# A change to a kernel

A Trainium2 kernel in raw Bass. Each change is traced through the code before it is run; then its result is given, and at the end why.

## The inputs

From the reference program:

~~~python
kernel_name = 'mk_cond_seq_d1_seqx_r2_1c16f7'
~~~

The reference program's inputs, by name, type and shape:

~~~text
x: float32 [16, 512, 512]
condB_gatescore: float32 [16]
L0_cond_Wq: float32 [512, 512]
L0_cond_bq: float32 [512]
L0_cond_Wk: float32 [512, 512]
L0_cond_bk: float32 [512]
L0_cond_Wv: float32 [512, 512]
L0_cond_bv: float32 [512]
L0_cond_Wo: float32 [512, 512]
L0_cond_bo: float32 [512]
L0_cond_W1: float32 [512, 2048]
L0_cond_b1: float32 [2048]
L0_cond_W2: float32 [2048, 512]
L0_cond_b2: float32 [512]
L0_cond_gamma1: float32 [512]
L0_cond_beta1: float32 [512]
L0_cond_gamma2: float32 [512]
L0_cond_beta2: float32 [512]
~~~

## The kernel

This version passes the check below. Parts that the changes do not touch are left out, as marked.

~~~python
from contextlib import ExitStack
import concourse.bass as bass
from concourse import mybir
ALU = mybir.AluOpType
ACT = mybir.ActivationFunctionType
AX_X = mybir.AxisListType.X
F32 = mybir.dt.float32
F16 = mybir.dt.float16
BF16 = mybir.dt.bfloat16
P = 128
T, C, NH, FF = 512, 512, 16, 2048
DH = C // NH
TT = T // P
DK = C // P
FJ = FF // P
# ... lines 16 to 26 left out
NG = len(GROUPS)
FIRST = [min(g for g, x in enumerate(GROUPS) if x[0] == qt) for qt in range(TT)]
LAST = [max(g for g, x in enumerate(GROUPS) if x[0] == qt) for qt in range(TT)]
PART_HEADS = [(0, 6), (6, 12), (12, 16)]
VP = len(PART_HEADS)
VW = 2 * DH + 2
PART_OF = {h: part for part, (a, b) in enumerate(PART_HEADS) for h in range(a, b)}
PART_LAST = {(qt, part): max(g for g, x in enumerate(GROUPS) if x[0] == qt and x[1] < PART_HEADS[part][1])
             for qt in range(TT) for part in range(VP)}
# ... lines 36 to 40 left out
FEED_USES = [u for j in sorted(FEED_AT) for u in FEED_AT[j]]
STEP_USES = {s: S(25 + s) for s in range(3, 19)}
STEP_USES.update({1: S(24, 25), 2: S(26, 27), 20: [("G", 3)]})
STEP_USES[5].append(("G", 2))
USES = FEED_USES + [u for s in sorted(STEP_USES) for u in STEP_USES[s]]
NU = len(USES)
assert sorted(USES) == sorted([("S", g) for g in range(NG)] + [("G", qt) for qt in range(TT)])
def feed_uses(j):
    n = sum(len(FEED_AT.get(k, ())) for k in range(j))
    return range(n, n + len(FEED_AT.get(j, ())))
GUARD_AT = {s: u[1] for s, us in STEP_USES.items() for u in us if u[0] == "G"}
STEPS = NG + 3
TAIL_CTX, TAIL_W, TAIL_ROWS, TAIL_H2 = 6, 7, 8, 10
F_MMS, W_MMS = 3 * FJ, 3 * DK
QUOTA = [4] * 7 + [5] * 4 + [6, 5] * 5 + [5] * 9 + [4] * 5 + [5] * 12
assert sum(QUOTA) == TT * F_MMS + (TT - 1) * W_MMS and len(QUOTA) == STEPS
EARLY, UNIT_MMS, UNIT_STEP, UNIT_QUOTA = 6, 3 * DK, 22, 3
# ... lines 58 to 66 stand in the diff
assert sum(map(len, FILLERS)) == len(_units) + len(_jobs) and not STEP_USES.get(UNIT_STEP)
def step_of(kind, t):
    return max(s for s in range(STEPS) if any(x[:2] == (kind, t) for x in FILLERS[s]))
# ... lines 70 to 94 stand in the diff
SQUARE_1 = {8: 0, 11: 1}
STAT_1 = 12
SPLIT_1 = {STAT_1 + 2 + n: k for n, k in enumerate(QUARTERS)}
SQUARE_2 = {21 + n: k for n, k in enumerate(QUARTERS)}
# ... lines 99 to 110 stand in the diff
    return 16 * (TT // 2 * i + t // 2 + 1)
def build(nc, x, gate, wq, bq, wk, bk, wv, bv, wo, bo, w1, b1, w2, b2, gamma1, beta1, gamma2, beta2, out):
    B = x.shape[0]
    x_rows = x.rearrange("b (t p) c -> b t p c", p=P)
    out_rows = out.rearrange("b (t p) c -> b t p c", p=P)
# ... lines 116 to 119 left out
    with ExitStack() as ctx:
        def sb(name, shape, dt=F32):
            return ctx.enter_context(nc.sbuf_tensor(name, shape, dt))
        def bank(name):
            return ctx.enter_context(nc.psum_tensor(name, [P, 512], F32))
        def sem(name):
            return ctx.enter_context(nc.semaphore(name))
        w_hi = sb("w_hi", [P, 4, DK, C], F16)
        w_lo = sb("w_lo", [P, 4, DK, C], F16)
        w1_hi, w1_lo = sb("w1_hi", [P, DK, FF], F16), sb("w1_lo", [P, DK, FF], F16)
        w2_hi, w2_lo = sb("w2_hi", [P, FJ, C], F16), sb("w2_lo", [P, FJ, C], F16)
        g_all = sb("g_all", [P, 2, FJ, T], F16)
# ... lines 132 to 134 left out
        qk_later = g_all[:, :, :, 0:T // 2].rearrange("p s (m d c) t -> p m s d c t", m=2, d=DK)
        w_stage = g_all[:].rearrange("p a j t -> p (a j t)").bitcast(F32)
        w1_stage = w_stage.rearrange("p (k n) -> p k n", k=DK)
        w2_stage = w_stage.rearrange("p (j c) -> p j c", j=FJ)
        stacks = sb("stacks", [P, 2, HPT, DK, T], F16)
        qkvo_stage = stacks[:].rearrange("p m j d t -> p (m j d t)").bitcast(F32).rearrange(
# ... lines 141 to 147 stand in the diff
        probs = sb("probs", [P, 3, 512])
        pt_hi, pt_lo = sb("pt_hi", [P, 3, 512], F16), sb("pt_lo", [P, 2, 512], F16)
        ctx_rows = sb("ctx_rows", [P, C])
# ... lines 151 to 164 stand in the diff
        max_cols, max_rows = sb("max_cols", [P, 2, NH], F16), sb("max_rows", [2 * NH, P], F16)
        st6, mv = sb("st6", [P, 2, 6]), sb("mv", [P, 2, 2])
        gates, gates_f = sb("gates", [P, B]), sb("gates_f", [P, B])
        small = sb("small", [P, 16])
        gate_now, gate_before = small[:, 0:1], small[:, 1:2]
        gam1, bet1 = sb("gam1", [P, DK]), sb("bet1", [P, DK])
# ... lines 171 to 177 stand in the diff
        sq_b, stat, pw = setup[:, 32:48], setup[:, 48:54], setup[:, 54:60]
        scale = sb("scale", [P, 6])
        veps, rstd, c_eps, pad = small[:, 2:4], small[:, 4:6], small[:, 6:7], small[:, 7:8]
        c_half = sb("c_half", [P, 6])
        gs = sb("gs", [P, 4, DK])
        exp_scale, log_p = small[:, 8:9], small[:, 9:10]
        co, cf, inv_s1, prod = small[:, 10:11], small[:, 11:12], small[:, 12:13], small[:, 13:16]
        score_ps = [bank("score0"), bank("score1")]
# ... lines 186 to 192 stand in the diff
        w2_in = [sem("w2_in0"), sem("w2_in1")]
        late_in = sem("late_in")
        consts_made = sem("consts_made")
        squared = sem("squared")
        biased = sem("biased")
        half_read = sem("half_read")
        stat_part = sem("stat_part")
        summed = sem("summed")
        stat_ready, powered = sem("stat_ready"), sem("powered")
        scaled = sem("scaled")
        chain = sem("chain")
        high_split, low_split = sem("high_split"), sem("low_split")
        bv_ready, bo_filled = sem("bv_ready"), sem("bo_filled")
        x_in = [sem("x_in0"), sem("x_in1")]
        res_in = [sem("res_in0"), sem("res_in1")]
        row_aux, row_stats = sem("row_aux"), sem("row_stats")
        row_veps, row_rstd = sem("row_veps"), sem("row_rstd")
# ... lines 210 to 215 stand in the diff
        scored, maxed = sem("scored"), sem("maxed")
        max_high, max_split, guarded, guard_set = sem("max_high"), sem("max_split"), sem("guarded"), sem("guard_set")
        exp_done, selected, used = sem("exp_done"), sem("selected"), sem("used")
        ctx_copied, ctx_aux, ctx_ready = sem("ctx_copied"), sem("ctx_aux"), sem("ctx_ready")
        wo_filled, att_ready = sem("wo_filled"), sem("att_ready")
        x1_ready, attb_ready, base_ready = sem("x1_ready"), sem("attb_ready"), sem("base_ready")
        gate_set = sem("gate_set")
        f1_filled, gelu_done, g_high, g_low = sem("f1_filled"), sem("gelu_done"), sem("g_high"), sem("g_low")
# ... lines 224 to 233 stand in the diff
            return ps[:].rearrange("p (c t) -> p c t", c=2)
        def heads_of(ps):
            return ps[:].rearrange("p (h d) -> p h d", h=NH)
        def value_part(i, qt, part):
            n, (a, b) = VP * (TT * i + qt) + part, PART_HEADS[part]
            return n, slice(a, b), value_ps[n % 2][:, 0:VW * (b - a)].rearrange("p (h m) -> p h m", m=VW)
        block = ctx.enter_context(nc.Block())
        STACK_DMAS = 2 * PARTS * HPT
        GUARD_DMAS = 2
        QKV = 3 * DK
        SPLITS = 3 * DK + 1
        @block.sync
        def _(sp):
            def stack_parts(i, m):
                if i == 0:
                    sp.wait_ge(low_split, SPLITS if m else 2 * DK)
                    if m == 1:
                        sp.wait_ge(bo_filled, 1)
                elif m == 0:
                    sp.wait_ge(p_filled, NG * i)
                sp.wait_ge(qkv_low, QKV * i + DK * (m + 1))
                for part, kind in enumerate(((0, 0, 1), (0, 1, 0))[m]):
                    for j in range(HPT):
                        sp.dma_start(stacks[DH * part:DH * (part + 1), m, j].rearrange("p d (c t) -> p d c t", c=2),
                                     qk_parts(i)[DH * j:DH * (j + 1), m, kind]).then_inc(stacked, 16)
            def load_x(i, t):
                sp.wait_ge(zrow_low, z_count(i, t - 2))
                sp.dma_start(xn[:, t % 2], x_rows[min(i + 1, B - 1), t]).then_inc(x_in[t % 2], 16)
            def z_turn(i, t):
# ... lines 263 to 271 stand in the diff
                    row = GUARD_ROW + part
                    sp.dma_start(stacks[row:row + 1, 0, :, :, qt * P:(qt + 1) * P].rearrange("r j d t -> r (j d) t"),
                                 max_rows[NH * part:NH * (part + 1), :]).then_inc(guarded, 16)
            def rows_out(i, t):
                store_out(i - 1, t)
                sp.dma_start(base[:, t], x_rows[i, t]).then_inc(res_in[t % 2], 16)
            def steps(i, first=False):
# ... lines 279 to 284 left out
                if i + 1 < B:
# ... lines 286 to 288 left out
                if i + 1 < B:
                    load_x(i + 1, 1)
                for s in range(STEPS):
                    if s in GUARD_AT:
# ... lines 293 to 298 stand in the diff
                        sp.wait_ge(low_split, SPLITS + DK // 2 * (2 - half))
                        rows = slice(FJ // 2 * half, FJ // 2 * (half + 1))
                        sp.dma_start(w2_stage[:, rows], w2_rows[:, rows]).then_inc(w2_in[half], 16)
            def iteration(i):
# ... lines 303 to 307 left out
            for tile, v in ((bet1, beta1), (gam1, gamma1)):
                sp.dma_start(tile[:], column(v), allow_slow_non_contiguous=True).then_inc(cols_in, 16)
            for m, w in enumerate((wq, wk, wv, wo)):
                sp.dma_start(qkvo_stage[:, m], w.rearrange("(k p) c -> p k c", p=P)).then_inc(w_in[m], 16)
            w1_rows, w2_rows = w1.rearrange("(k p) n -> p k n", p=P), w2.rearrange("(j p) c -> p j c", p=P)
            sp.wait_ge(late_in, 16 * LATE)
            sp.dma_start(w1_stage[:, DK // 2:], w1_rows[:, DK // 2:]).then_inc(w1_in[1], 16)
            stack_parts(0, 0)
            stack_parts(0, 1)
            for t in range(2):
                sp.wait_ge(side_filled, t + 3)
                sp.dma_start(xn[:, t], x_rows[1, t]).then_inc(x_in[t], 16)
            sp.wait_ge(stacked, 16 * STACK_DMAS)
            sp.dma_start(w1_stage[:, 0:DK // 2], w1_rows[:, 0:DK // 2]).then_inc(w1_in[0], 16)
# ... lines 322 to 327 left out
            sp.wait_ge(stored, 16 * (TT * B + 1))
        @block.gpsimd
        def _(pool):
            pool.memset(c_half[:], -0.5).then_inc(consts_made, 1)
            pool.memset(c_eps, EPS).then_inc(consts_made, 1)
            pool.memset(ones, 1.0).then_inc(consts_made, 1)
# ... lines 334 to 356 left out
            def residual_bias(i, t):
                pool.wait_ge(x1_ready, TT * i + t + 1)
                pool.tensor_tensor(att[:], att[:], b2_row[:], ALU.add).then_inc(attb_ready, 1)
            def residual(i, t, first):
                pool.wait_ge(att_ready, TT * i + t + 1)
                if not first:
                    pool.wait_ge(res_in[t % 2], 16 * (TT // 2 * (i - 1) + t // 2 + 1))
                pool.tensor_tensor(x1[:], base[:, t], att[:], ALU.add).then_inc(x1_ready, 1)
            def split_max(i, qt):
                n = TT * i + qt
                row = rmax[:, qt % 2].rearrange("p j d -> p (j d)")
                pool.wait_ge(maxed, NU * i + USES.index(("S", LAST[qt])) + 1)
                if n:
                    pool.wait_ge(max_split, n)
                pool.tensor_scalar(neg_max[:], row, -1.0 / GUARD_SCALE, None, ALU.mult).then_inc(max_high, 1)
                pool.tensor_scalar(max_cols[:, 0], row, -1.0 / GUARD_SCALE, None, ALU.mult).then_inc(max_high, 1)
                pool.wait_ge(max_high, 2 * n + 2)
                pool.tensor_tensor(max_cols[:, 1], neg_max[:], max_cols[:, 0], ALU.subtract).then_inc(max_split, 1)
# ... lines 375 to 385 left out
            def attention(i, first):
# ... lines 387 to 399 left out
                for s in range(STEPS):
# ... lines 401 to 409 left out
                    if s - 1 in W_EVAC:
                        residual(i, W_EVAC[s - 1], first)
                    if s - 2 in W_EVAC:
                        residual_bias(i, W_EVAC[s - 2])
                    if s in STATS_AT:
                        inverse_std(n + ROW_ORDER.index(STATS_AT[s]) + 1, int(STATS_AT[s][0] == "h2"))
# ... lines 416 to 423 left out
            for i in range(1, B):
                attention(i, False)
                tail(i + 1)
        @block.scalar
# ... lines 428 to 434 stand in the diff
                    act.wait_ge(z_turned[t % 2], z_turns(i, t - 2))
# ... lines 436 to 441 stand in the diff
                    for t in (TT - 2, TT - 1):
                        act.wait_ge(z_turned[t % 2], z_turns(i, t))
                act.wait_ge(selected, NG * i + g + 1)
                if NG * i + g >= 3:
                    act.wait_ge(used, NG * i + g - 2)
                act.activation(pt_hi[:, g % 3, 0:width], probs[:, g % 3, 0:width], ACT.Copy).then_inc(p_high, 1)
            def high_of(kind, n, ps):
                dst = z_hi if kind == "z" else h2_hi
                act.activation(dst[:, :, n * P:(n + 1) * P], ps[:].rearrange("p (k t) -> p k t", k=DK), ACT.Copy).then_inc(side_high, 1)
            def unit_high(i, j):
                m, n = j // DK, j % DK
                act.wait_ge(qkv_filled, QKV * i + j + 1)
# ... lines 454 to 456 left out
                else:
                    act.activation(v_hi[:, n], heads_of(unit_ps(i, j)), ACT.Copy).then_inc(qkv_high, 1)
            def project(i, first):
                for j in range(0 if first else EARLY, QKV):
                    unit_high(i, j)
                    if j == TAIL_CTX and not first:
                        high(i, ("ctx", TT - 1))
# ... lines 464 to 472 left out
            def feed_1(f, last_item=False):
                for j in range(FJ):
                    if j in Z_TURN and not last_item:
                        z_rows_high(f + 1, Z_TURN[j])
                    act.wait_ge(f1_filled, FJ * f + j + 1)
                    if j >= 2:
                        act.wait_ge(g_low, FJ * f + j - 1)
                    act.activation(probs[:, j % 2], hidden_bank(j)[:], ACT.Gelu, bias=b_1[:, j:j + 1],
                                   scale=inv_s1).then_inc(gelu_done, 1)
            def exps(i, g, first):
                width = GROUPS[g][2] * (GROUPS[g][0] + 1) * P
                act.wait_ge(p_filled, NG * i + g + 1)
                if g < 2 and not first:
                    act.wait_ge(g_low, FJ * i - 1 + g)
# ... lines 487 to 502 left out
            def split_high(m, k):
                if m == 3:
                    act.activation(w_hi[:, 3], qkvo_stage[:, 3], ACT.Copy,
                                   scale=scale[:, 3:4]).then_inc(high_split, 1)
                    return
                act.activation(w_hi[:, m, k], qkvo_stage[:, m, k], ACT.Copy,
                               scale=gs[:, m, k:k + 1]).then_inc(high_split, 1)
            def item_0_rows(tiles):
                for t in tiles:
                    act.wait_ge(side_filled, t + 1)
                    high_of("z", t, trans_ps[t % 2])
            def context_copy(i, qt, part):
# ... lines 515 to 521 stand in the diff
                for s in range(STEPS):
                    if s < NG:
                        exps(i, s, first)
                    if 1 <= s <= NG:
# ... lines 526 to 533 stand in the diff
                        if s in SQUARE_1:
                            act.wait_ge(w1_in[0], 16)
                            square_1(SQUARE_1[s])
                        if s in SPLIT_1:
                            k = SPLIT_1[s]
                            act.wait_ge(scaled, 3)
                            act.activation(w1_hi[:, k], w1_stage[:, k], ACT.Copy,
# ... lines 541 to 546 left out
                        if s in SPLIT_2:
                            k = SPLIT_2[s]
                            act.wait_ge(scaled, 4)
                            act.activation(w2_hi[:, 4 * k:4 * k + 4], w2_stage[:, 4 * k:4 * k + 4], ACT.Copy,
                                           scale=scale[:, 5:6]).then_inc(high_split, 1)
                context_copy(i, TT - 1, VP - 1)
            x_tiles = x_rows[0].rearrange("t p c -> p t c")
            for t in range(0, TT, 2):
                act.dma_start(base[:, t:t + 2], x_tiles[:, t:t + 2]).then_inc(x_first[t // 2], 16)
# ... lines 556 to 588 left out
        def _(pe):
# ... lines 590 to 593 left out
            def scores_t(i, g, first):
# ... lines 595 to 601 left out
                if g == 0:
                    pe.wait_ge(side_low, side(i, ("h2", TT - 1)) + 1 if i else TT)
                if g == 1 and not first:
                    pe.wait_ge(gelu_done, FJ * i)
# ... lines 606 to 614 left out
            def side_turn(i, job, ps):
                kind, n = job
                if kind == "ctx":
                    pe.wait_ge(ctx_ready, VP * (TT * (i - (n == TT - 1)) + n + 1))
                    rows = ctx_rows[:]
                else:
                    pe.wait_ge(h2_ready, TT * (i - (n == TT - 1)) + n + 1)
                    rows = x1[:]
                turn(ps, [rows[:, k * P:(k + 1) * P] for k in range(DK)], side_filled)
# ... lines 624 to 632 left out
            def unit_mm(i, j, step):
                m, n = j // DK, j % DK
                ps = unit_ps(i, j)
                if step == 0:
                    if j == 0:
# ... lines 638 to 640 left out
                        else:
                            pe.wait_ge(side_low, TT)
                    if i == 0 and n == 0:
                        pe.wait_ge(low_split, DK * (m + 1))
                    if j >= 2:
                        pe.wait_ge(qkv_low, QKV * i + j - 1)
# ... lines 647 to 649 left out
                ws, zs = ((w_hi, z_hi), (w_hi, z_lo), (w_lo, z_hi))[part]
                if m < 2:
                    a, b = ws[:, m, k, n * P:(n + 1) * P], zs[:, k]
                else:
                    a, b = zs[:, k, n * P:(n + 1) * P], ws[:, m, k]
                mm = pe.matmul(ps[:], a, b, start=(step == 0), stop=(step == UNIT_MMS - 1))
                if step == UNIT_MMS - 1:
                    mm.then_inc(qkv_filled, 1)
            def project(i, first):
                for j in range(0 if first else EARLY, QKV):
# ... lines 660 to 663 left out
                    if first and j == DK:
                        pe.wait_ge(late_in, 16 * LATE)
                        pe.wait_ge(w1_in[1], 16)
                        beta_2(score_ps[0], range(FJ), QUARTERS[:2]).then_inc(biased, 1)
            def ahead(i, j, first):
                for u in feed_uses(j):
# ... lines 670 to 683 stand in the diff
                        for n, (ws, hs) in enumerate(((w1_hi, h2_hi), (w1_hi, h2_lo), (w1_lo, h2_hi))):
                            last = pe.matmul(ps[:], ws[:, k, j * P:(j + 1) * P], hs[:, k],
                                             start=(k == 0 and n == 0), stop=(k == DK - 1 and n == 2))
                    last.then_inc(f1_filled, 1)
            def feed_2(f, t, n):
                if n == 0 and t == 0:
# ... lines 690 to 707 stand in the diff
                if n == W_MMS - 1:
                    mm.then_inc(wo_filled, 1)
# ... lines 710 to 716 stand in the diff
                        feed_2(i - 1, t, n)
            def score_use(i, u, first):
                kind, g = USES[u]
                ps = score_ps[u % 2]
                if u == 0:
                    pe.wait_ge(stacked, 16 * STACK_DMAS * (i + 1))
                if u < 2:
                    pe.wait_ge(qkv_low, QKV * (i + 1) - 1 + u)
                if NU * i + u >= 2:
                    pe.wait_ge(maxed, NU * i + u - 1)
                if kind == "G":
# ... lines 728 to 748 left out
            def values(i, g, first):
                qt, h0, heads = GROUPS[g]
                pe.wait_ge(p_low, NG * i + g + 1)
                for a in range(heads):
# ... lines 753 to 755 left out
                    if h == 0 and n >= 2:
                        pe.wait_ge(ctx_ready, n - 1)
# ... lines 758 to 765 left out
            def ff_setup(s):
                if s in BETA_AT:
                    if s == min(BETA_AT):
                        pe.wait_ge(w1_in[0], 16)
                        pe.wait_ge(qkv_low, QKV)
                    last = beta_2(ff_ps, BETA_AT[s], QUARTERS[2:])
                    if s == max(BETA_AT):
                        last.then_inc(biased, 1)
                if s in (STAT_1 + 1, STAT_2 + 1):
                    k = 4 if s == STAT_1 + 1 else 5
                    pe.wait_ge(stat_part, k - 2)
                    pe.matmul(ff_ps[:, k:k + 1], ones, stat[:, k:k + 1], start=True, stop=True,
                              skip_group_check=True).then_inc(summed, 1)
            def attention(i, first):
                if first:
                    pe.wait_ge(half_read, 1)
                    for j in range(FJ):
                        ahead(i, j, first)
                u = len(FEED_USES)
                for s in range(STEPS):
                    jobs = FILLERS[s]
                    half = (len(jobs) + 1) // 2
                    for _ in STEP_USES.get(s, ()):
                        score_use(i, u, first)
                        u += 1
# ... lines 791 to 804 stand in the diff
                    if first:
                        ff_setup(s)
            pe.wait_ge(consts_made, CONSTS)
            def beta_2(ps, tiles, quarters):
# ... lines 809 to 813 left out
            def item_0_rows(tiles):
                for t in tiles:
                    pe.wait_ge(z_ready, t + 1)
                    if t >= 2:
                        pe.wait_ge(side_low, t - 1)
                    turn(trans_ps[t % 2], [xn[:, t % 2, k * P:(k + 1) * P] for k in range(DK)], side_filled)
# ... lines 820 to 832 left out
            pe.matmul(value_ps[1][:, 0:4], ones, stat[:, 0:4], start=True, stop=True).then_inc(summed, 1)
# ... lines 834 to 844 left out
            for i in range(1, B):
# ... lines 846 to 848 left out
            for j in range(QKV):
                tail_step(B, j)
            feed_1(B - 1, last_item=True)
            for t in range(TT):
                for n in range(F_MMS):
                    feed_2(B - 1, t, n)
        @block.vector
        def _(dve):
# ... lines 857 to 861 left out
            def low_of(kind, n, ps):
                hi, lo = (z_hi, z_lo) if kind == "z" else (h2_hi, h2_lo)
                cols = slice(n * P, (n + 1) * P)
                dve.tensor_tensor(lo[:, :, cols], ps[:].rearrange("p (k t) -> p k t", k=DK),
# ... lines 866 to 872 stand in the diff
                if NG * i + g >= 2:
                    dve.wait_ge(used, NG * i + g - 1)
                dve.tensor_tensor(pt_lo[:, g % 2, 0:width], probs[:, g % 3, 0:width],
                                  pt_hi[:, g % 3, 0:width], ALU.subtract).then_inc(p_low, 1)
            def tail_step(i, j):
                if j == TAIL_CTX:
                    low(i, ("ctx", TT - 1))
                if j == TAIL_W:
                    attention_rows(i - 1, TT - 1, trans_ps[1])
                if j == TAIL_ROWS:
                    dve.wait_ge(x1_ready, TT * i)
                    row_statistics(TT + 2 * TT * i, 1, x1[:])
                if j == TAIL_ROWS + 1:
                    base_rows(i - 1, TT - 1)
                    norm(TT + 2 * TT * i, 1, x1[:], x1[:], h2_ready)
                if j == TAIL_H2:
                    low(i, ("h2", TT - 1))
            def row_statistics(n, which, rows):
                dve.bn_stats(st6[:, which], rows).then_inc(row_aux, 1)
# ... lines 892 to 894 left out
            def norm(n, which, dst, rows, ready):
                dve.wait_ge(row_rstd, n)
                dve.tensor_scalar(dst, rows, mv[:, which, 0:1], rstd[:, which:which + 1], ALU.subtract,
                                  ALU.mult).then_inc(ready, 1)
            def unit_low(i, j):
                m, n = j // DK, j % DK
                dve.wait_ge(qkv_high, QKV * i + j + 1)
                if m < 2:
                    dve.scalar_tensor_tensor(qk_parts(i)[:, m, 1, n], halves(unit_ps(i, j)), bs_qk[:, m, n:n + 1],
                                             qk_parts(i)[:, m, 0, n], ALU.add, ALU.subtract).then_inc(qkv_low, 1)
                else:
                    dve.tensor_tensor(v_lo[:, n], heads_of(unit_ps(i, j)), v_hi[:, n],
                                      ALU.subtract).then_inc(qkv_low, 1)
            def project(i, first):
                for j in range(0 if first else EARLY, QKV):
# ... lines 910 to 917 left out
                    if first and j == DK + 2:
# ... lines 919 to 921 left out
                        dve.tensor_tensor(b_1[:], b_1[:], score_ps[0][:, 0:FJ], ALU.add).then_inc(half_read, 1)
            def split_low(m, k):
                dve.wait_ge(high_split, m * DK + k + 1)
                if m == 3:
                    dve.scalar_tensor_tensor(w_lo[:, 3], qkvo_stage[:, 3], scale[:, 3:4], w_hi[:, 3], ALU.mult,
                                             ALU.subtract).then_inc(low_split, 1)
                    return
                dve.scalar_tensor_tensor(w_lo[:, m, k], qkvo_stage[:, m, k], gs[:, m, k:k + 1], w_hi[:, m, k],
                                         ALU.mult, ALU.subtract).then_inc(low_split, 1)
            def hidden_parts(f, j, last_item):
                dve.wait_ge(gelu_done, FJ * f + j + 1)
                if j == 0 and not last_item:
                    dve.wait_ge(stacked, 16 * STACK_DMAS * (f + 2))
                dve.tensor_scalar(g_hi[:, j], probs[:, j % 2], scale[:, 4:5], None,
                                  ALU.mult).then_inc(g_high, 1)
                dve.wait_ge(g_high, FJ * f + j + 1)
                dve.scalar_tensor_tensor(g_lo[:, j], probs[:, j % 2], scale[:, 4:5], g_hi[:, j],
                                         ALU.mult, ALU.subtract).then_inc(g_low, 1)
# ... lines 940 to 959 left out
            def z_low(i, j):
                if j in Z_TURN:
                    t = Z_TURN[j]
                    dve.wait_ge(zrow_high, z_count(i, t))
                    dve.tensor_tensor(z_parts(t)[:, 1], xn[:, t % 2], z_parts(t)[:, 0], ALU.subtract).then_inc(zrow_low, 1)
            def score_read(i, u):
                kind, g = USES[u]
# ... lines 967 to 975 left out
                if heads == 1:
                    row = score_ps[u % 2][:, 0:width]
                    dve.tensor_tensor_reduce(row, row, mask_wide[:, T - width:T], 1.0, LOWEST, ALU.add, ALU.max,
# ... lines 979 to 982 left out
            def context(i, qt, part):
                n, heads, ps = value_part(i, qt, part)
                rows = ctx_rows[:].rearrange("p (h d) -> p h d", h=NH)[:, heads]
                dve.wait_ge(ctx_copied, n + 1)
                dve.reciprocal(rsums[:, heads], ps[:, :, DH]).then_inc(ctx_aux, 1)
                dve.tensor_tensor(rows, rows, ps[:, :, 0:DH], ALU.add).then_inc(ctx_aux, 1)
                dve.wait_ge(ctx_aux, 2 * n + 2)
                dve.tensor_tensor(rows, rows, rsums[:, heads].unsqueeze(2).to_broadcast(list(rows.shape)),
# ... lines 991 to 996 stand in the diff
                dve.wait_ge(attb_ready, TT * i + t + 1)
                dve.scalar_tensor_tensor(base[:, t], att[:], gate_now, base[:, t], ALU.mult,
# ... lines 999 to 1007 stand in the diff
                    dve.wait_ge(biased, 3)
                    dve.wait_ge(half_read, 1)
                    link(dve.tensor_tensor(b_1[:], b_1[:], ff_ps[:, 0:FJ], ALU.add))
                    link(dve.tensor_tensor(sq_b, b_1[:], b_1[:], ALU.mult))
# ... lines 1012 to 1014 left out
                    dve.scalar_tensor_tensor(stat[:, 4:5], red[:, 0, 0:1], 1.0 / C, red[:, 1, 0:1], ALU.mult,
# ... lines 1016 to 1019 left out
                if s in (STAT_1 + 1, STAT_2 + 1):
                    k = 4 if s == STAT_1 + 1 else 5
                    dve.wait_ge(summed, k - 2)
                    dve.tensor_scalar(stat[:, k:k + 1], ff_ps[:, k:k + 1], TINY, None,
                                      ALU.add).then_inc(stat_ready, 1)
                    dve.wait_ge(powered, k - 2)
                    link(dve.tensor_scalar(scale[:, k:k + 1], pw[:, k:k + 1], NORM_TO, None, ALU.mult))
                    if k == 4:
                        link(dve.reciprocal(inv_s1, scale[:, 4:5]))
                        dve.tensor_scalar(gs[:, 3], gam2[:], scale[:, 4:5], None, ALU.mult).then_inc(scaled, 1)
                    else:
                        dve.memset(pad, 0.0).then_inc(stored, 16)
                        link(dve.tensor_tensor(prod[:, 2:3], scale[:, 4:5], scale[:, 5:6], ALU.mult))
                        dve.reciprocal(cf, prod[:, 2:3]).then_inc(out_ready, 1)
                        dve.wait_ge(out_ready, 1)
                        dve.tensor_scalar(gates_f[:], gates[:], cf, None, ALU.mult).then_inc(scaled, 1)
                if s in SPLIT_1:
                    k = SPLIT_1[s]
                    dve.wait_ge(high_split, SPLITS + QUARTERS.index(k) + 1)
                    dve.scalar_tensor_tensor(w1_lo[:, k], w1_stage[:, k], gs[:, 3, k:k + 1], w1_hi[:, k],
                                             ALU.mult, ALU.subtract).then_inc(low_split, 1)
                if s in SPLIT_2:
                    k = SPLIT_2[s]
                    dve.wait_ge(high_split, SPLITS + DK + QUARTERS.index(k) + 1)
                    rows = slice(4 * k, 4 * k + 4)
                    dve.scalar_tensor_tensor(w2_lo[:, rows], w2_stage[:, rows], scale[:, 5:6], w2_hi[:, rows],
                                             ALU.mult, ALU.subtract).then_inc(low_split, 1)
            def attention(i, first):
                n = TT + 2 * TT * i
                if first:
                    for j in range(QKV):
                        z_rows(i, Z_TAIL_STATS.get(j), Z_TAIL_NORM.get(j))
                    for j in range(FJ):
# ... lines 1053 to 1056 left out
                for s in range(STEPS):
                    if s in F_EVAC and not first:
                        output_rows(i - 1, F_EVAC[s])
                    if 2 <= s <= NG + 1:
                        probs_low(i, s - 2)
                    for _ in STEP_USES.get(s, ()):
                        score_read(i, u)
# ... lines 1064 to 1076 stand in the diff
                    if s in NORM_AT:
                        norm(n + ROW_ORDER.index(NORM_AT[s]) + 1, 1, x1[:], x1[:], h2_ready)
                    if s in BASE_AT:
                        base_rows(i, BASE_AT[s])
                    if first:
                        ff_setup(s)
                context(i, TT - 1, VP - 1)
                if not first:
                    output_rows(i - 1, TT - 1)
            for t in range(0, TT, 2):
                dve.wait_ge(x_first[t // 2], 16)
                row_statistics(t + 1, 0, base[:, t])
                row_statistics(t + 2, 1, base[:, t + 1])
                for u in (t, t + 1):
                    if t >= 2:
                        dve.wait_ge(side_filled, u - 1)
                    norm(u + 1, u % 2, xn[:, u % 2], base[:, u], z_ready)
                for u in (t, t + 1):
                    dve.wait_ge(side_high, u + 1)
                    low_of("z", u, trans_ps[u % 2])
# ... lines 1097 to 1118 left out
            dve.tensor_scalar(gs[:, 2], gam1[:], scale[:, 2:3], None, ALU.mult).then_inc(scaled, 1)
# ... lines 1120 to 1137 left out
            for i in range(1, B):
                project(i, False)
                dve.wait_ge(base_ready, TT * i)
                dve.tensor_copy(gate_now, gates[:, i:i + 1]).then_inc(gate_set, 1)
                dve.wait_ge(out_ready, TT * (i - 1) + 1)
                dve.tensor_copy(gate_before, gates_f[:, i - 1:i]).then_inc(gate_set, 1)
# ... lines 1144 to 1146 left out
            dve.wait_ge(out_ready, TT * (B - 1) + 1)
            dve.tensor_copy(gate_before, gates_f[:, B - 1:B]).then_inc(gate_set, 1)
            dve.wait_ge(gate_set, 2 * B)
# ... lines 1150 to 1157 left out
def kernel(**inputs):
# ... lines 1159 to 1163 left out
    for name in _INS:
        a = np.ascontiguousarray(inputs[name])
        arrays["in_" + name] = a
        args.append(nc.dram_tensor("in_" + name, a.shape, mybir.dt.from_np(a.dtype), kind="ExternalInput").ap())
    shape = inputs["x"].shape
    args.append(nc.dram_tensor("out_0", shape, F32, kind="ExternalOutput").ap())
# ... lines 1170 to 1172 left out
~~~

## The check

Each version is built for the chip and then run in the instruction-level simulator with its race detector on. The run must end, and the outputs must be finite and agree with the reference within bounds. A version can fail by a data race, a semaphore race, a deadlock, NaN or inf, wrong values, a read of memory that it has not written, or a refusal by the build. The simulator fills memory that was never written with NaN and refuses most reads of bytes that still belong to an earlier tile.

## Change 1, to the kernel above

~~~diff
--- before.py
+++ after.py
@@ -58,9 +58,10 @@
 CTX_EVAC = {5: (0, 0), 6: (0, 1), 7: (0, 2), 11: (1, 0), 14: (1, 1), 16: (1, 2), 22: (2, 0), 28: (2, 1), 31: (2, 2),
             38: (3, 0), 44: (3, 1), STEPS: (3, 2)}
 assert all(s >= PART_LAST[part] + 4 for s, part in CTX_EVAC.items())
-CTX_AT = {0: 9, 1: 18, 2: 32}
-_jobs = [(kind, t, n) for t in range(TT) for kind, count in (("F", F_MMS), ("W", W_MMS if t < TT - 1 else 0))
-         for n in range(count)]
+W_AFTER = 10
+_w_jobs = [[]] + [[("W", t, n) for n in range(W_MMS)] for t in range(TT - 1)]
+_f_jobs = [[("F", t, n) for n in range(F_MMS)] for t in range(TT)]
+_jobs = [job for fs, ws in zip(_f_jobs, _w_jobs) for job in fs[:W_AFTER] + ws + fs[W_AFTER:]]
 _units = [("Q", u, n) for u in range(EARLY) for n in range(UNIT_MMS)]
 FILLERS = [_units[max(0, s - UNIT_STEP) * UNIT_QUOTA:max(0, s + 1 - UNIT_STEP) * UNIT_QUOTA] +
            _jobs[sum(QUOTA[:s]):sum(QUOTA[:s + 1])] for s in range(STEPS)]
@@ -70,25 +71,24 @@
 F_EVAC = {step_of("F", t) + 1: t for t in range(TT)}
 W_EVAC = {step_of("W", t) + 1: t for t in range(TT - 1)}
 UNIT_EVAC = {step_of("Q", u) + 1: u for u in range(EARLY)}
-W_DONE = [sum(e < s for e in W_EVAC) for s in range(STEPS)]
-_W_STEPS = [s for s in range(STEPS) if any(x[0] == "W" for x in FILLERS[s])]
-NORMS = {("h2", 0): (16, 18, 20), ("h2", 1): (27, 28, 30), ("h2", 2): (40, 42, 44)}
+NORMS = {("h2", t): (e + 2, e + 4, e + 5) for e, t in W_EVAC.items()}
 Z_TAIL_STATS, Z_TAIL_NORM = {10: 0}, {11: 0}
 Z_STATS, Z_NORM, Z_TURN = {0: 1, 4: 2, 9: 3}, {1: 1, 6: 2, 11: 3}, {0: 0, 3: 1, 8: 2, 13: 3}
 ROW_ORDER = [("z", t) for t in range(TT)] + list(NORMS)
 STATS_AT = {at[0]: tile for tile, at in NORMS.items()}
 NORM_AT = {at[1]: tile for tile, at in NORMS.items()}
 BASE_AT = {at[2]: t for (kind, t), at in NORMS.items() if kind == "h2"}
-assert all(NORMS["h2", t][0] >= e + 2 for e, t in W_EVAC.items()) and sorted(STATS_AT) == list(STATS_AT)
-SIDE = [[] for _ in range(STEPS)]
-for _t in range(TT - 1):
-    SIDE[CTX_AT[_t]].append(("ctx", _t))
-for _tile, _at in NORMS.items():
-    SIDE[_at[2]].append(_tile)
-assert max(map(len, SIDE)) == 1 and not any(SIDE[s] for s in _W_STEPS)
-assert not any(SIDE[s] and SIDE[s + 1] for s in range(STEPS - 1))
-CTX_TURN = {t: s for s in range(STEPS) for kind, t in SIDE[s] if kind == "ctx"}
-W_START = {t: min(s for s in _W_STEPS if any(x[:2] == ("W", t) for x in FILLERS[s])) for t in range(TT - 1)}
+ROW_AT = {8: ("ctx", 0), 17: ("ctx", 1), 22: ("h2", 0), 32: ("ctx", 2), 36: ("h2", 1), 45: ("h2", 2)}
+ROW_JOBS = [ROW_AT[s] for s in sorted(ROW_AT)]
+W_START = {t: min(s for s in range(STEPS) if any(x[:2] == ("W", t) for x in FILLERS[s])) for t in range(TT - 1)}
+for _s, (_kind, _t) in ROW_AT.items():
+    if _kind == "ctx":
+        assert max(s for s, x in CTX_EVAC.items() if x == (_t, VP - 1)) < _s and _s + 4 <= W_START[_t]
+    else:
+        assert NORMS["h2", _t][1] < _s and all(t != _t + 1 or _s + 1 < e for e, t in W_EVAC.items())
+for _e, _t in F_EVAC.items():
+    assert _t in (0, TT) or max(s for s, t in BASE_AT.items() if t == _t - 1) < _e < min(
+        [e for e, t in W_EVAC.items() if t == _t] + [STEPS + 3]) - 2
 assert all(f < w for f, w in zip(F_EVAC, W_EVAC))
 QUARTERS = [2, 3, 0, 1]
 BETA_AT = {4 + n: range(2 * n, 2 * n + 2) for n in range(FJ // 2)}
@@ -99,12 +99,11 @@
 STAT_2 = 25
 W2_LOAD = {16: 1, 18: 0}
 SPLIT_2 = {STAT_2 + 2 + n: k for n, k in enumerate(QUARTERS)}
-_ORDER = [("ctx", TT - 1), ("h2", TT - 1)] + [job for jobs in SIDE for job in jobs]
-LAST_SIDE = _ORDER[-1]
-def on_trans(job):
-    return job[1] == TT - 1
+_ORDER = [("ctx", TT - 1), ("h2", TT - 1)]
 def side(i, job):
     return len(_ORDER) * i + (TT - 2) + _ORDER.index(job)
+def row_count(i, job):
+    return len(ROW_JOBS) * i + ROW_JOBS.index(job) + 1
 def z_count(i, t):
     return TT * i + t + 1
 def z_turns(i, t):
@@ -141,7 +140,8 @@
             "p (m k c) -> p m k c", m=4, k=DK)
         z_all = sb("z_all", [P, 2, DK, T], F16)
         z_hi, z_lo = z_all[:, 0], z_all[:, 1]
-        h2_hi, h2_lo = sb("h2_hi", [P, DK, T], F16), sb("h2_lo", [P, DK, T], F16)
+        h2_all = sb("h2_all", [P, 2, DK, T], F16)
+        h2_hi, h2_lo = h2_all[:, 0], h2_all[:, 1]
         v_all = sb("v_all", [P, TT, NH, VW], F16)
         v_hi, v_lo = v_all[:, :, :, 0:DH], v_all[:, :, :, DH + 2:VW]
         base = sb("base", [P, TT, C])
@@ -151,14 +151,14 @@
         att = sb("att", [P, C])
         xn = sb("xn", [P, 2, C])
         x1 = sb("x1", [P, C])
-        out_sb = sb("out_sb", [P, C])
+        row_parts = sb("row_parts", [P, 2, C], F16)
         bo_row, b2_row = sb("bo_row", [P, C]), sb("b2_row", [P, C])
         mask_wide = sb("mask_wide", [P, T], BF16)
         mask = mask_wide[:, T - P:T]
         ident_b = sb("ident_b", [P, P], BF16)
         ident_h = sb("ident_h", [P, P], F16)
         ident = sb("ident", [P, P])
-        ones = out_sb[:, 0:P]
+        ones = w2_lo[:, FJ - 1, C // 2:].bitcast(F32)
         bv_wide = att[:].rearrange("p (k n) -> p k n", k=DK)
         rsums = sb("rsums", [P, NH])
         rmax, neg_max = sb("rmax", [P, 2, HPT, DK]), sb("neg_max", [P, NH])
@@ -171,7 +171,7 @@
         gam2, bet2 = sb("gam2", [P, DK]), sb("bet2", [P, DK])
         b_qkv, b_1 = sb("b_qkv", [P, 3, DK]), sb("b_1", [P, FJ])
         bs_qk = sb("bs_qk", [P, 2, DK])
-        setup = out_sb[:, P:]
+        setup = h2_all[:, 0, 0, T - P:T].bitcast(F32)
         sq_w = setup[:, 0:16].rearrange("p (m k) -> p m k", m=4)
         sq_f = setup[:, 16:24].rearrange("p (m k) -> p m k", m=2)
         red = setup[:, 24:32].rearrange("p (m k) -> p m k", m=2)
@@ -186,7 +186,7 @@
         trans_ps = [bank("trans0"), bank("trans1")]
         value_ps = [bank("value0"), bank("value1")]
         dense_ps = [bank("dense0"), bank("dense1")]
-        side_ps, ff_ps = dense_ps
+        ff_ps = dense_ps[1]
         cols_in, x_first = sem("cols_in"), [sem("x_first0"), sem("x_first1")]
         w_in = [sem(f"w_in{m}") for m in range(4)]
         w1_in = [sem("w1_in0"), sem("w1_in1")]
@@ -210,6 +210,8 @@
         z_ready, h2_ready = sem("z_ready"), sem("h2_ready")
         zrow_high, zrow_low, z_turned = sem("zrow_high"), sem("zrow_low"), [sem("z_turned0"), sem("z_turned1")]
         side_filled, side_high, side_low = sem("side_filled"), sem("side_high"), sem("side_low")
+        rows_high, rows_low = sem("rows_high"), sem("rows_low")
+        ctx_turned, h2_turned = sem("ctx_turned"), sem("h2_turned")
         p_filled, p_high, p_low = sem("p_filled"), sem("p_high"), sem("p_low")
         qkv_filled, qkv_high, qkv_low = sem("qkv_filled"), sem("qkv_high"), sem("qkv_low")
         stacked = sem("stacked")
@@ -224,10 +226,17 @@
         f2_filled, out_ready, stored = sem("f2_filled"), sem("out_ready"), sem("stored")
         def hidden_bank(j):
             return trans_ps[1] if j == FJ - 1 else dense_ps[j % 2]
+        def turned(i, job):
+            kind, t = job
+            return (ctx_turned if kind == "ctx" else h2_turned), 16 * ((TT - 1) * i + t + 1)
         def z_parts(t):
             return (pt_lo if t % 2 else pt_hi)[:, 0:2]
         def qk_parts(i):
             return qk_later if i else qk_first
+        def ff_bank(t):
+            return dense_ps[(t + 1) % 2]
+        def w_bank(i, t):
+            return ff_bank(t) if i else dense_ps[0]
         def unit_ps(i, j):
             return (score_ps if i else dense_ps)[j % 2]
         def halves(ps):
@@ -263,9 +272,14 @@
                 sp.wait_ge(zrow_low, z_count(i, t))
                 sp.dma_start_transpose(z_all[:].rearrange("p s k t -> p (s k) t")[:, :, t * P:(t + 1) * P],
                                        z_parts(t).rearrange("p s c -> p (s c)")).then_inc(z_turned[t % 2], 16)
+            def row_turn(i, job):
+                kind, t = job
+                sp.wait_ge(rows_low, row_count(i, job))
+                sp.dma_start_transpose(h2_all[:].rearrange("p s k t -> p (s k) t")[:, :, t * P:(t + 1) * P],
+                                       row_parts[:].rearrange("p s c -> p (s c)")).then_inc(turned(i, job)[0], 16)
             def store_out(f, t):
                 sp.wait_ge(out_ready, TT * f + t + 2)
-                sp.dma_start(out_rows[f, t], out_sb[:]).then_inc(stored, 16)
+                sp.dma_start(out_rows[f, t], att[:]).then_inc(stored, 16)
             def guard_rows(i, qt):
                 sp.wait_ge(maxed, NU * i + USES.index(("G", qt)) + 1)
                 for part in range(2):
@@ -293,6 +307,8 @@
                         guard_rows(i, GUARD_AT[s])
                     if s in F_EVAC and not first:
                         rows_out(i, F_EVAC[s])
+                    if s - 1 in ROW_AT:
+                        row_turn(i, ROW_AT[s - 1])
                     if first and s in W2_LOAD:
                         half = W2_LOAD[s]
                         sp.wait_ge(biased, 3)
@@ -428,7 +444,7 @@
         def _(act):
             def high(i, job):
                 act.wait_ge(side_filled, side(i, job) + 1)
-                high_of(*job, trans_ps[0] if on_trans(job) else side_ps)
+                high_of(*job, trans_ps[0])
             def z_rows_high(i, t):
                 act.wait_ge(z_ready, TT * (i + 1) + t + 1)
                 if t >= 2:
@@ -436,6 +452,17 @@
                 elif i:
                     act.wait_ge(used, NG * i)
                 act.activation(z_parts(t)[:, 0], xn[:, t % 2], ACT.Copy).then_inc(zrow_high, 1)
+            def row_high(i, job):
+                kind, t = job
+                if kind == "ctx":
+                    act.wait_ge(ctx_ready, VP * (TT * i + t + 1))
+                else:
+                    act.wait_ge(h2_ready, TT * i + t + 1)
+                n = ROW_JOBS.index(job)
+                if n or i:
+                    act.wait_ge(*turned(i if n else i - 1, ROW_JOBS[n - 1]))
+                rows = ctx_rows if kind == "ctx" else x1
+                act.activation(row_parts[:, 0], rows[:], ACT.Copy).then_inc(rows_high, 1)
             def probs_high(i, g):
                 width = GROUPS[g][2] * (GROUPS[g][0] + 1) * P
                 if g == 0:
@@ -515,7 +542,10 @@
                 n, heads, ps = value_part(i, qt, part)
                 act.wait_ge(used, NG * i + PART_LAST[qt, part] + 1)
                 if part == 0 and n:
-                    act.wait_ge(side_filled, side(i, ("ctx", (qt - 1) % TT)) + 1)
+                    if qt:
+                        act.wait_ge(rows_low, row_count(i, ("ctx", qt - 1)))
+                    else:
+                        act.wait_ge(side_filled, side(i, ("ctx", TT - 1)) + 1)
                 act.activation(ctx_rows[:].rearrange("p (h d) -> p h d", h=NH)[:, heads], ps[:, :, DH + 2:VW],
                                ACT.Copy).then_inc(ctx_copied, 1)
             def attention(i, first):
@@ -526,8 +556,8 @@
                         probs_high(i, s - 1)
                     if s in UNIT_EVAC and not first and i + 1 < B:
                         unit_high(i + 1, UNIT_EVAC[s])
-                    for job in SIDE[s]:
-                        high(i, job)
+                    if s in ROW_AT:
+                        row_high(i, ROW_AT[s])
                     if s + 1 in CTX_EVAC and s + 1 < STEPS:
                         context_copy(i, *CTX_EVAC[s + 1])
                     if first:
@@ -670,14 +700,16 @@
                     score_use(i, u, first)
             def feed_1(f, last_item=False):
                 pe.wait_ge(side_low, side(f + 1, ("h2", TT - 1)) + 1)
+                pe.wait_ge(*turned(f, ("h2", TT - 2)))
                 for j in range(FJ):
                     ps = hidden_bank(j)
                     if not last_item:
                         ahead(f + 1, j, False)
                     if j >= 2:
                         pe.wait_ge(gelu_done, FJ * f + j - 1)
-                    elif j == 1:
+                    elif j == 0:
                         pe.wait_ge(out_ready, TT * f + 1)
+                        pe.wait_ge(att_ready, TT * f + TT - 1)
                     if j == FJ - 1:
                         pe.wait_ge(att_ready, TT * (f + 1))
                     for k in range(DK):
@@ -690,18 +722,30 @@
                     pe.wait_ge(g_low, FJ * (f + 1) - 2)
                 elif n == F_MMS - 6 and t == 0:
                     pe.wait_ge(g_low, FJ * (f + 1))
+                elif n == 0 and t == 1:
+                    pe.wait_ge(gelu_done, FJ * (f + 1))
                 elif n == 0:
-                    pe.wait_ge(out_ready, TT * f + t + 1)
+                    pe.wait_ge(out_ready, TT * f + t)
+                    if f + 1 < B:
+                        pe.wait_ge(att_ready, TT * (f + 1) + t - 1)
                 j = n // 3
                 gsrc, wsrc = ((g_hi, w2_hi), (g_hi, w2_lo), (g_lo, w2_hi))[n % 3]
-                mm = pe.matmul(ff_ps[:], gsrc[:, j, t * P:(t + 1) * P], wsrc[:, j],
+                mm = pe.matmul(ff_bank(t)[:], gsrc[:, j, t * P:(t + 1) * P], wsrc[:, j],
                                start=(n == 0), stop=(n == F_MMS - 1))
                 if n == F_MMS - 1:
                     mm.then_inc(f2_filled, 1)
             def output(i, t, n, ps):
                 if n == 0:
-                    pe.wait_ge(side_low, side(i + (t == TT - 1), ("ctx", t)) + 1 + (
-                        sum(map(len, SIDE[CTX_TURN[t] + 1:W_START[t]])) if t < TT - 1 else 0))
+                    if t == TT - 1:
+                        pe.wait_ge(side_low, side(i + 1, ("ctx", t)) + 1)
+                    else:
+                        pe.wait_ge(*turned(i, ("ctx", t)))
+                        if i:
+                            pe.wait_ge(out_ready, TT * (i - 1) + t + 2)
+                        elif t:
+                            pe.wait_ge(att_ready, t)
+                        else:
+                            pe.wait_ge(qkv_low, QKV)
                 k = n // 3
                 csrc, wsrc = ((h2_hi, w_hi), (h2_hi, w_lo), (h2_lo, w_hi))[n % 3]
                 mm = pe.matmul(ps[:], csrc[:, k, t * P:(t + 1) * P], wsrc[:, 3, k], start=(n == 0), stop=(n == W_MMS - 1))
@@ -710,7 +754,7 @@
             def dense(i, first, jobs):
                 for kind, t, n in jobs:
                     if kind == "W":
-                        output(i, t, n, side_ps)
+                        output(i, t, n, w_bank(i, t))
                     elif kind == "Q" and not first and i + 1 < B:
                         unit_mm(i + 1, t, n)
                     elif kind == "F" and not first:
@@ -791,14 +835,6 @@
                     if s < NG:
                         scores_t(i, s, first)
                     dense(i, first, jobs[:half])
-                    for job in SIDE[s]:
-                        if job == ("ctx", 0):
-                            pe.wait_ge(qkv_low if first else gelu_done, QKV if first else FJ * i)
-                        else:
-                            pe.wait_ge(side_low, side(i, job))
-                        if W_DONE[s]:
-                            pe.wait_ge(att_ready, TT * i + W_DONE[s])
-                        side_turn(i, job, side_ps)
                     dense(i, first, jobs[half:])
                     if 3 <= s < NG + 3:
                         values(i, s - 3, first)
@@ -866,7 +902,11 @@
                                   hi[:, :, cols], ALU.subtract).then_inc(side_low, 1)
             def low(i, job):
                 dve.wait_ge(side_high, side(i, job) + 1)
-                low_of(*job, trans_ps[0] if on_trans(job) else side_ps)
+                low_of(*job, trans_ps[0])
+            def row_low(i, job):
+                dve.wait_ge(rows_high, row_count(i, job))
+                rows = ctx_rows if job[0] == "ctx" else x1
+                dve.tensor_tensor(row_parts[:, 1], rows[:], row_parts[:, 0], ALU.subtract).then_inc(rows_low, 1)
             def probs_low(i, g):
                 width = GROUPS[g][2] * (GROUPS[g][0] + 1) * P
                 dve.wait_ge(p_high, NG * i + g + 1)
@@ -991,6 +1031,8 @@
                                   ALU.mult).then_inc(ctx_ready, 1)
             def attention_rows(i, t, ps):
                 dve.wait_ge(wo_filled, TT * i + t + 1)
+                if i:
+                    dve.wait_ge(stored, 16 * (TT * (i - 1) + t + 2))
                 dve.scalar_tensor_tensor(att[:], ps[:], co, bo_row[:], ALU.mult,
                                          ALU.add).then_inc(att_ready, 1)
             def base_rows(i, t):
@@ -999,9 +1041,9 @@
                                          ALU.add).then_inc(base_ready, 1)
             def output_rows(f, t):
                 dve.wait_ge(f2_filled, TT * f + t + 1)
-                dve.wait_ge(base_ready, TT * (f + 1))
+                dve.wait_ge(base_ready, TT * (f + 1) + (t if f + 1 < B else 0))
                 dve.wait_ge(stored, 16 * (TT * f + t + 1))
-                dve.scalar_tensor_tensor(out_sb[:], ff_ps[:], gate_before, base[:, t], ALU.mult,
+                dve.scalar_tensor_tensor(att[:], ff_bank(t)[:], gate_before, base[:, t], ALU.mult,
                                          ALU.add).then_inc(out_ready, 1)
             def ff_setup(s):
                 if s == STAT_1:
@@ -1064,13 +1106,12 @@
                         u += 1
                     if s in UNIT_EVAC and not first and i + 1 < B:
                         unit_low(i + 1, UNIT_EVAC[s])
-                    if s > 0:
-                        for job in SIDE[s - 1]:
-                            low(i, job)
+                    if s - 1 in ROW_AT:
+                        row_low(i, ROW_AT[s - 1])
                     if s in CTX_EVAC:
                         context(i, *CTX_EVAC[s])
                     if s in W_EVAC:
-                        attention_rows(i, W_EVAC[s], side_ps)
+                        attention_rows(i, W_EVAC[s], w_bank(i, W_EVAC[s]))
                     if s in STATS_AT:
                         dve.wait_ge(x1_ready, TT * i + STATS_AT[s][1] + 1)
                         row_statistics(n + ROW_ORDER.index(STATS_AT[s]) + 1, 1, x1[:])
~~~

### Trace

1. The hunks in order.
   - Job tables: `_jobs` places ten F matmuls of tile t+1 ahead of the twelve W of tile t.
   - `NORMS` is derived. `SIDE`, `W_DONE`, `CTX_TURN` go. `ROW_AT`, `ROW_JOBS` and asserts come.
   - `_ORDER` shrinks to two jobs; `row_count` is new.
   - `h2_all` merges h2_hi/h2_lo. `out_sb` goes and `row_parts` comes (2048 B per partition each). `ones` moves into w2_lo, `setup` into h2_all.
   - `side_ps` goes. Four semaphores: rows_high, rows_low, ctx_turned, h2_turned. Helpers `turned`, `ff_bank`, `w_bank`.
   - SP: `row_turn`; stores read `att`. ACT: `row_high`, new `context_copy` wait.
   - PE: new waits in feed_1, feed_2, output; turns leave the step loop. DVE: `row_low`, new waits in attention_rows and output_rows.

2. Job table. F_MMS = 48, W_MMS = 12, STEPS = 7+4+10+9+5+12 = 47, so NG = 44. Quota sums: 28 after step 6, 48 after 10, 59 after 12, 70 after 14, 108 after 21, 118 after 23, 133 after 26, 168 after 34, 178 after 36, 193 after 39, 228 after 46. Jobs: F0 0-47, F1 48-57, W0 58-69, F1 70-107, F2 108-117, W1 118-129, F2 130-167, F3 168-177, W2 178-189, F3 190-227. Hence F_EVAC = {11:0, 22:1, 35:2, 47:3}, W_EVAC = {15:0, 27:1, 40:2}, W_START = {12, 24, 37}.

3. Asserts. NORMS are (17,19,20), (29,31,32), (42,44,45). Ctx jobs: 7<8 and 12<=12; 16<17 and 21<=24; 31<32 and 36<=37. H2 jobs: 19<22 and 23<27; 31<36 and 37<40; 44<45. F_EVAC: 20<22<25, 32<35<38, 45<47<48. f<w: 11<15, 22<27, 35<40. The build gets past them all.

4. `ones` is 256 fp16 read as 128 fp32 in row 15 of w2_lo. Could a split overwrite it early? The printed last reader is the matmul at step STAT_2+1 = 26, and DVE waits `summed` there. Row 15 is written with k = 3 at step 28 by DVE itself. Closed.

5. `setup` is 128 fp16 read as 64 fp32, h2_hi k=0, columns 384-511; indices reach 60. In item 0 `row_turn` writes only tiles 0 to 2, columns 0-383. Tile 3 is written by `high_of` in the tail, after ACT has waited `scaled` 4, which follows DVE's waits on `summed` and `powered` for k=5. Closed.

6. Dense banks, i>=1. ff_bank: t=0,2 use dense1, t=1,3 use dense0; w_bank is the same. W0 (dense1) waits `out_ready >= TT*(i-1)+2`; out_ready starts at 1 from setup, so that is F0 evacuated. W1 waits for F1, W2 for F2. F1 (dense0) waits all gelus, so hidden tile 14 is read. F0 (dense1) waits g_low FJ*(f+1)-2, so tile 13 is read. F2 (dense1) waits out_ready TT*f+2 (F0 out) and att_ready TT*(f+1)+1 (W0 out). F3 (dense0) waits F1 out and W1 out. The open F1 and W0 groups lie in different banks, so neither start flag clears the other's has_written bits, which the Trainium skill's PSUM page scopes to one bank and quadrant.

7. Next feed_1: at j = 0 it waits out_ready TT*f+1 (F3 of the item before) and att_ready TT*f+3 (W2), which frees both banks. For f=0 the value 1 comes from setup after the ff_ps reads. In item 0 all W use dense0: W0 waits qkv_low 12, W1 and W2 wait att_ready 1 and 2, and ff_setup stays in dense1. For the last item F2 and F3 need only the output evacuations, since no W runs beside them.

8. `att` as output row. Can F1's output at step 22 overwrite att before base_rows(i,0) reads it? output_rows waits `base_ready >= TT*(f+1)+t` = 4i+1, met by the base_rows at step 20; that one waited attb_ready, so Pool is finished too. Can attention_rows overwrite a row being stored? It waits stored 16*(TT*(i-1)+t+2): 16 from pad, then each store through (i-1,t). For i=1, t=0 that is 32, store 0. Full multiples with serialized stores count correctly. In the last drain base_ready 4B covers all att reads but the stores', which the `stored` wait in output_rows covers. Closed for data.

9. Could that stored wait hang? SP issues the stores at steps 11, 22, 35; DVE needs them at 15, 27, 40. Nothing SP meets earlier needs a later DVE step. For tile 3, DVE waits in tail step j=7; the SP call of `rows_out` for it is in left-out lines. The same call raises the `res_in` that Pool's residual waits on before x1_ready, which DVE awaits at j=8, so the call cannot sit much later. Only a placement that needs a DVE step after that wait would differ. This is a small residual doubt.

10. `row_parts`. row_high waits the turn of the previous job: ctx0, ctx1, h2_0, ctx2, h2_1, h2_2, then next item's ctx0 waits h2_2. row_low waits rows_high, and row_turn waits rows_low. Does a second transpose let a shared semaphore be met early? No: each turn reaches its full 16 before the next row is even split, so `16*((TT-1)*i+t+1)` is unambiguous. All transposes are issued from SP, one stream as the DMA page defines it; 2-byte data, 128 partitions, SBUF destination.

11. Transposed layout: input column (s k p) goes to h2_all[p, (s k), t block], the z pattern. h2_hi is s=0, h2_lo s=1, matching row_parts 0 and 1.

12. h2_all columns. The h2 turn of tile t overwrites ctx t, read by W t; h2_ready follows att_ready, which follows wo_filled. The ctx turn of the next item overwrites h2 read by feed_1; DVE passed all gelu_done waits before its rows_low. feed_1 waits h2_turned 16*(3f+3) and side_low for tile 3. Closed.

13. `x1` and `ctx_rows`. residual(i,1) at Pool step 28 waits the att_ready of DVE step 27; row_low of h2_0 is at DVE step 23, behind rows_high, and VectorE is strict FIFO. h2_1: 37 before 40. h2_2: 46 before the tail. context_copy of a first part waits rows_low of the previous ctx (steps 9, 18, 33 against ACT steps 10, 21, 37), or side_filled for tile 3. Same-engine read after write is covered: DVE's row_low waits rows_high, which waited h2_ready or ctx_ready.

14. Side counts: side(1, ctx3) = 2+2 = 4, after four item-0 turns; the h2 job is 5; item 2 starts at 6. scores_t, feed_1 and output(t=3) use the same formula.

15. SP order: row_turn at 9, 18, 23, 33, 37, 46; guards at 5, 20; W2 loads at 16, 18, waiting DVE steps 15 and 17. Each waits only on steps no later than its own. PE waits turned ctx at 12, 24, 37, fed by SP 9, 18, 33. No cycle.

16. Weighing. No fault is certain or even likely on the printed lines. The riskiest new access is the reuse of `att` for output rows; it closes by `dve.wait_ge(base_ready, TT * (f + 1) + (t if f + 1 < B else 0))` and by the `stored` wait in attention_rows. The remaining doubt is the hidden SP position of tile 3's store. The forecast is a pass.

Verdict before the run: it passes the check (chance of passing: 88 in 100).

### Result

The version passed the check. It also gave the right result on a Trainium2 chip.

## Why change 1 passed

A near version failed with a data race:

~~~text
RaceCondition: Single-core race (core 0)
WRITE(att) without proper synchronization with prior op READ(att) which is DVE instruction #497, but this WRITE is only synchronized with DVE instructions through #493.
Prior Instruction I-33527 : DVE TensorScalarPtr wait:S[attb_ready]>=5 out=[dt.float32@base_set:[[2048, 128], [1, 512]]] in=[dt.float32@att_set:[[512, 128], [1, 512]], dt.float32@small_set:[[16, 128], [1, 1]], dt.float32@base_set:[[2048, 128], [1, 512]]] op0=AluOpType.mult reverse0=False op1=AluOpType.add reverse1=False apply_transpose=False is_tensor_scalar_addr=False is_scalar_tensor_tensor=True is_tensor_tensor_scan=False negate_second_output=False  update:S[base_ready]++1
[cut]
~~~

From that version to this one:

~~~diff
--- before.py
+++ after.py
@@ -1042,5 +1042,5 @@
             def output_rows(f, t):
                 dve.wait_ge(f2_filled, TT * f + t + 1)
-                dve.wait_ge(base_ready, TT * (f + 1))
+                dve.wait_ge(base_ready, TT * (f + 1) + (t if f + 1 < B else 0))
                 dve.wait_ge(stored, 16 * (TT * f + t + 1))
                 dve.scalar_tensor_tensor(att[:], ff_bank(t)[:], gate_before, base[:, t], ALU.mult,
~~~

The place that could most easily break is the reuse of `att`. It holds the attention row, which `base_rows` reads, and now also the finished row that `output_rows` writes.

`output_rows(0, 1)` runs at DVE step 22 of item 1, two steps after `base_rows(1, 0)` at step 20. The passing wait is `dve.wait_ge(base_ready, TT * (f + 1) + (t if f + 1 < B else 0))`, here 4 + 1 = 5. `base_rows(1, 0)` makes that fifth increment.

The near version waits only for `TT * (f + 1)` = 4, which item 0 has already supplied. Its message names the read by `wait:S[attb_ready]>=5`, with `att` as input and `base_ready` incremented: `base_rows(1, 0)`, from TT*1 + 0 + 1. The message does not name the write; it is likely `output_rows(0, 1)`.

The rule comes from the message: program order on DVE does not count as synchronization, so a write after a read on DVE needs a wait or an explicit drain that covers the read. The Trainium skill's VectorE page shows a hazard only for read after write on one engine. Whether the near version would harm a chip is not run.

The stores that read `att` are covered by the `stored` waits in `attention_rows` and `output_rows`.

The trace in hindsight. The forecast was right. Step 8 decided it: it asked whether F1's output can overwrite `att` before `base_rows(i,0)` reads it, and closed that with `base_ready` 4i+1, the very term that the near version lacks. Recounting gives the same `F_EVAC`, `W_EVAC`, `NORMS` and bank assignments. Step 9 rested on left-out lines for tile 3's store. The pass settles that doubt as to deadlock, and also the aliases of steps 4 and 5 and the bank turns of steps 6 and 7, for the inputs run. The correct chip run agrees with it.

To carry over. When a buffer takes on a second role on one engine, match each overwrite with the last read of the old role, and check that the awaited count covers that read, by its own increment or that of a later compute instruction of its engine, directly or through another engine, and not only the previous item's total.
